# A change to a kernel

A Trainium2 kernel in raw Bass. Each change is traced through the code before it is run; then its result is given, and at the end why.

## The inputs

The reference program's inputs, by name, type and shape:

~~~text
L0_attn_u: float32 [4, 1024, 256]
L0_attn_in_w: float32 [256, 768]
L0_attn_in_b: float32 [768]
L0_attn_short_w: float32 [768, 3]
L0_attn_short_b: float32 [768]
L0_attn_mlp_w1: float32 [3, 64]
L0_attn_mlp_b1: float32 [64]
L0_attn_mlp_w2: float32 [64, 64]
L0_attn_mlp_b2: float32 [64]
L0_attn_mlp_w3: float32 [64, 64]
L0_attn_mlp_b3: float32 [64]
L0_attn_mlp_wo: float32 [64, 256]
L0_attn_freq: float32 [1, 64]
L0_attn_filt_bias: float32 [256]
L0_attn_out_w: float32 [256, 256]
L0_attn_out_b: float32 [256]
L0_ffn_w1: float32 [1024, 256]
L0_ffn_b1: float32 [1024]
L0_ffn_w2: float32 [256, 1024]
L0_ffn_b2: float32 [256]
L0_c: float32 [4, 256]
L0_wmod: float32 [256, 1536]
L1_attn_Wq: float32 [256, 1024]
L1_attn_Wk: float32 [256, 256]
L1_attn_Wv: float32 [256, 256]
L1_attn_Wo: float32 [1024, 256]
L1_ffn_Wr: float32 [256, 8]
L1_ffn_br: float32 [8]
L1_ffn_W1: float32 [8, 256, 256]
L1_ffn_b1: float32 [8, 256]
L1_ffn_W2: float32 [8, 256, 256]
L1_ffn_b2: float32 [8, 256]
L1_c: float32 [4, 256]
L1_wmod: float32 [256, 1536]
~~~

## The kernel

This version passes the check below. Parts that the changes do not touch are left out, as marked.

~~~python
from contextlib import ExitStack
import numpy as np
import concourse.bass as bass
from concourse import mybir
F32 = mybir.dt.float32
F32R = mybir.dt.float32r
U32 = mybir.dt.uint32
ALU = mybir.AluOpType
ACT = mybir.ActivationFunctionType
AX = mybir.AxisListType.X
P = 128
B, L, D = 4, 1024, 256
NT = L // P
ND = D // P
HALF = 512
NHALF = L // HALF
EPS = 1e-5
S = 256
NB = L // S
ST = S // P
FILT = 64
EMB = 3
INNER = 3 * D
FFN_TURN = 5
FFN_LOW = 4
HID = 1024
NH1 = HID // P
HEADS, KV, HD = 16, 4, 64
GQ = HEADS // KV
QCOL, KCOL, VCOL = 0, HEADS * HD, (HEADS + KV) * HD
QKV = (HEADS + 2 * KV) * HD
TURNS = 4 + 2 * (KV - 1)
SCALE = HD ** -0.5
MASKED = -1e30
QRING = 2
PRING = 8
EXPERTS, TOPK = 8, 2
E_ORDER = (4, 2, 5, 3, 0, 1)
PAIRS = ((0, 1), (1, 1), (0, 2), (1, 2), (0, 0), (0, 3), (1, 3), (2, 2), (2, 3), (3, 3))
POOL_PAIRS = ((1, 1), (1, 2), (1, 3), (2, 2))
DVE_PAIRS = tuple(p for p in PAIRS if p not in POOL_PAIRS)
LN_FFN, LN_ATT, LN_MOE, LN_NEXT = range(4)
NLOADED = 16
PI_DOWN = 3.1415925
TWO_PI_HI = 6.28125
TWO_PI_LO = float(2 * np.pi - 6.28125)
ROUND = float(1.5 * 2 ** 23)
def shape_constants():
# ... lines 49 to 66 left out
    rope = np.tile(np.stack([cos.T, sin.T], axis=1), (P // (HD // 2), 1, 1))
    c = lambda a: np.ascontiguousarray(a, dtype=np.float32)
    return {"fwd": c(fwd), "inv": c(inv), "zT": c(z.T), "decay": c(decay), "rope": c(rope)}
def adaln_hyena_binffn_gqa_moe(nc, d, out, gate_scratch, kf_scratch, q_scratch, k_scratch, scratch):
    es = ExitStack()
    with es:
        def sb(name, shape, dt=F32, stack=es):
            return stack.enter_context(nc.sbuf_tensor(name, shape, dt))
        def sem(name):
            return es.enter_context(nc.semaphore(name))
# ... lines 77 to 99 left out
        escale = sb("escale", [P, 2, D])
# ... lines 101 to 103 left out
        var = sb("var", [P, NT])
        rstd = sb("rstd", [P, NT])
        hT = sb("hT", [P, 2, ND, L], F32R)
        hfull = sb("hfull", [P, 2, HALF])
        hrow = sb("hrow", [P, NT, D])
        tmp = sb("tmp", [P, 2, 2, D])
        zT = tmp[0:EMB, :, :, :].rearrange("p a b n -> p (a b n)")
        gabs, gsgn = hfull[0:B, 0, :], hfull[0:B, 1, :]
        with ExitStack() as a:
# ... lines 113 to 149 left out
        with ExitStack() as a:
            with ExitStack() as a3:
# ... lines 152 to 155 left out
                k2 = sb("k2", [HD + 1, 2, L], F32R, a3)
                v1 = sb("v1", [P, KV, NT, HD + 1], F32, a3)
                pT = sb("pT", [P, PRING, HALF], F32, a3)
                split = sb("split", [P, 2, 2, HALF], F32R, a3)
                orow = sb("orow", [P, NT, P], F32, a3)
                mx = sb("mx", [P, 2, NT], F32, a3)
                nm = sb("nm", [P, 2, NT], F32, a3)
                nmr = sb("nmr", [NT, 2, P], F32R, a3)
                den = sb("den", [P, 2, 4], F32, a3)
        with ExitStack() as a:
# ... lines 166 to 177 left out
            topi = sb("topi", [1, 8], U32, a)
        def turned(k):
            n = k if k < 4 else 2 + k % 2
            return oT[:, 2 * n:2 * n + 2, :].rearrange("p a n -> p (a n)").rearrange("p (k n) -> p k n", n=HALF)
        def split_of(k):
            if k in (2,) or k >= 4:
                return split[:, :, :, :]
            at = 4 * (k % 3)
            return pT[:, at:at + 4, :].bitcast(F32R).rearrange("p (a e) n -> p a e n", a=2)
        ps = es.enter_context(nc.psum_tensor("ps", [P, 8, HALF], F32))
        bar = sem("bar")
        go = {e: sem("go_" + e) for e in ("tensor", "vector", "scalar", "gpsimd")}
        weights_stored = sem("weights_stored")
        stored = sem("stored")
        names = ["loaded", "loaded_filter", "loaded_c", "loaded_windows", "const_made", "filter_angle",
                 "filter_sine", "kern_done", "kf_done", "abs_done", "silu_done", "gate_rows", "gate_stored",
                 "mod_picked", "x_loaded", "x_next_loaded", "gates_loaded", "gates_mixed", "var_done",
                 "rstd_done", "hrow_done", "hT_done", "bias_added", "tap_made", "tap_done", "edge_done", "conv_done", "vx_done",
                 "vrow_done", "prod_done", "y_dve", "y_pool", "yv_done", "gelu_done", "g_lo_done", "h_lo_done",
                 "w1_split", "sgn_done", "raw_used", "loaded_raw", "l0_loaded", "rope_a", "rope_done", "rope_hi", "rope_lo",
                 "rope_stored0", "rope_stored1", "first_loaded", "q_loaded0", "q_loaded1", "k_loaded0", "k_loaded1",
                 "v_done", "nm_done", "nmr_done", "m_loaded0", "m_loaded1",
                 "exp_done", "masked_done", "o_done", "oT_done", "top_done", "w1_loaded0", "w1_loaded1",
                 "expert_loaded0", "expert_loaded1", "egelu_done", "x_done"]
        s = {}
# ... lines 203 to 209 left out
        def m_loaded(u):
            return s[f"m_loaded{u % QRING}"], 16 * (u // QRING + 1)
        def q_loaded(u):
            return s[f"q_loaded{u % QRING}"], 48 * (u // QRING + 1)
        def k_loaded(g):
            return s[f"k_loaded{g % 2}"], 48 * (g // 2 + 1)
        def rope_stored(k):
            return s[f"rope_stored{k % 2}"], 16 * (k // 2 + 1)
        class Banks:
            def __init__(self):
                self.reset()
            def reset(self):
                self.at, self.uses, self.frees, self.owner, self.chunk = 0, [0] * 8, [0] * 8, [None] * 8, {}
            def take(self, pe, key, n=1, until=None, at=None):
                if at is None:
                    while self.at % n:
# ... lines 226 to 241 left out
            def wait(self, eng, key):
                b, use = self.chunk[key]
                eng.wait_ge(ready[b], use)
                return b
        banks = {"setup": Banks(), "batch": Banks()}
        def part_ends(eng, name):
            eng.drain().then_inc(bar, 1)
            eng.wait_ge(go[name], 1)
            eng.sem_clear(go[name])
        def tapped(e):
            return {0: x0[:, e % ND, :], 1: x1[:, :], 2: vx[:, e % ND, :]}[e // ND]
        block = es.enter_context(nc.Block())
        @block.tensor
        def _(pe):
            mm, tr = nc.tensor.matmul, nc.tensor.transpose
            def split_mm(o, lhs, rhs, tiles):
                pairs = [(a, c, q) for q in range(tiles) for a, c in ((0, 0), (0, 1), (1, 0))]
                for n, (a, c, q) in enumerate(pairs):
                    i = mm(o, lhs(a, q), rhs(c, q), start=n == 0, stop=n == len(pairs) - 1)
                return i
            def sign_mm(o, lhs, rhs, pairs):
                for n, (a, q) in enumerate(pairs):
                    i = mm(o, lhs(a, q), rhs(a, q), start=n == 0, stop=n == len(pairs) - 1)
                return i
# ... lines 266 to 322 left out
            def normed(k, h):
                for dt in range(ND):
                    b = bk.take(pe, ("ln", k, h, dt), until=(s["hT_done"], (k * NHALF + h) * ND + dt + 1))
                    for u in range(4):
                        t = 4 * h + u
                        if dt == 0:
                            pe.wait_ge(s["hrow_done"], k * NT + t + 1)
                        i = tr(ps[:, b, u * P:(u + 1) * P], hrow[:, t, dt * P:(dt + 1) * P], ident[:, :])
                    i.then_inc(ready[b], 1)
# ... lines 332 to 335 left out
            def h_ready(k, h):
                pe.wait_ge(s["h_lo_done"], (k * NHALF + h + 1) * ND)
            def project(k, col):
                for e in range(2):
                    b = bk.take(pe, ("rope", k, e), until=(s["rope_a"], 2 * k + e + 1))
                    h, c = k % 2 if k >= 4 else k // 2, col + e * P
                    split_mm(ps[:, b, :], lambda a, q: wqkv[:, a, q, c:c + P],
                             lambda a, q: hT[:, a, q, h * HALF:(h + 1) * HALF], ND).then_inc(ready[b], 1)
            def project_values(h):
                for t in range(4 * h, 4 * h + 4, 2):
                    b = bk.take(pe, ("v", t), until=(s["v_done"], t // 2 + 1))
                    for u in range(2):
                        i = split_mm(ps[:, b, u * KV * HD:(u + 1) * KV * HD],
                                     lambda a, q: hT[:, a, q, (t + u) * P:(t + u + 1) * P],
                                     lambda a, q: wqkv[:, a, q, VCOL:QKV], ND)
                    i.then_inc(ready[b], 1)
            def score_rows(u, i):
                g, r, n = u // GQ, u % QRING, (i + 1) * P
                b = bk.take(pe, ("rows", u, i), 1 if n <= HALF else 2)
                if u == 0 and i == 0:
                    pe.wait_ge(s["first_loaded"], 16 * 6)
                elif i == (0 if u else 4):
                    pe.wait_ge(*q_loaded(u))
                    if u % GQ == 0:
                        pe.wait_ge(*k_loaded(g))
                for c in range(0, n, HALF):
                    e = min(n, c + HALF)
                    q = mm(ps[:, b + c // HALF, 0:e - c], qhh[:, r, i * P:(i + 1) * P], khl[:, g % 2, c:e],
                           start=True, stop=True)
                q.then_inc(ready[b], 1)
            def turn_maxima(u):
                b = bk.take(pe, ("nm", u), until=(s["nmr_done"], u + 1))
                pe.wait_ge(s["nm_done"], u + 1)
                tr(ps[0:NT, b, 0:P], nm[:, u % 2, :], ident[:, :]).then_inc(ready[b], 1)
            def score_cols(u, c, j):
                g, r = u // GQ, u % QRING
                lo, hi = max(c * HALF, j * P), (c + 1) * HALF
                b = bk.take(pe, ("cols", u, c, j), until=(s["exp_done"], 12 * u + 4 * c + j + 1))
                if c == 0 and j == 0:
                    pe.wait_ge(*m_loaded(u))
                mm(ps[:, b, 0:hi - lo], khl[:, g % 2, j * P:(j + 1) * P], qhh[:, r, lo:hi], start=True, stop=False)
                mm(ps[:, b, 0:hi - lo], k2[:, g % 2, j * P:(j + 1) * P], q2[:, r, lo:hi], start=False, stop=True)\
                    .then_inc(ready[b], 1)
            def values(u, c, i, b):
                g = u // GQ
                if i == 0 and u == 0:
                    pe.wait_ge(s["v_done"], NT // 2)
                pe.wait_ge(s["masked_done"], NT * u + i + 1)
                for j in range(i + 1):
                    lo = max(c * HALF, j * P)
                    slot = (12 * u + 4 * c + j) % PRING
                    q = mm(ps[:, b, (i % 4) * (HD + 1):(i % 4 + 1) * (HD + 1)],
                           pT[:, slot, i * P - lo:(i + 1) * P - lo], v1[:, g, j, :],
                           start=j == 0, stop=j == i)
                return q
            def turn_outputs(w):
                for h in range(NHALF):
                    b = bk.take(pe, ("o", w, h), until=(s["oT_done"], NHALF * w + h + 1))
                    pe.wait_ge(s["o_done"], 4 * w + 2 + h + 1)
                    for u in range(4):
                        i = tr(ps[:, b, u * P:(u + 1) * P], orow[:, 4 * h + u, :], ident[:, :])
                    i.then_inc(ready[b], 1)
            def gated_rows(dt):
                pe.wait_ge(s["vx_done"], dt + 1)
                for h in range(NHALF):
                    b = bk.take(pe, ("vrow", dt, h), until=(s["vrow_done"], dt * NHALF + h + 1), at=2 * dt + h)
                    for u in range(4):
                        i = tr(ps[:, b, u * P:(u + 1) * P], vx[:, dt, (4 * h + u) * P:(4 * h + u + 1) * P],
                               ident[:, :])
                    i.then_inc(ready[b], 1)
            def up_rows(n, e):
                for h in range(NHALF):
                    b = bk.take(pe, ("up", n, h), until=(s["conv_done"], n + 1), at=(2 * n + 4 * (n // 4)) % 8 + h)
                    split_mm(ps[:, b, :], lambda a, q: in_w[:, a, q, e * P:(e + 1) * P],
                             lambda a, q: hT[:, a, q, h * HALF:(h + 1) * HALF], ND).then_inc(ready[b], 1)
            def spectra(j):
                pe.wait_ge(s["vrow_done"], NHALF * (ND - 1) + j // 2 + 1)
                b = bk.take(pe, ("vf", j), 2, at=2 * j)
                for c in range(2):
                    for f in range(ST):
                        for q in range(ST):
                            i = mm(ps[:, b + c, f * D:(f + 1) * D], fwd[:, q, (ST * c + f) * P:(ST * c + f + 1) * P],
                                   vrow[:, ST * j + q, :], start=q == 0, stop=q == ST - 1)
                i.then_inc(ready[b], 1)
            def inverse(ip):
                pe.wait_ge(s["y_dve"], DVE_PAIRS.index((3, 3) if ip else (0, 0)) + 1)
                pe.wait_ge(s["y_pool"], POOL_PAIRS.index((2, 2) if ip else (1, 1)) + 1)
                for dt in range(ND):
                    b = bk.take(pe, ("y", ip, dt))
                    for u in range(2):
                        blk = 2 * ip + u
                        for q in range(2 * ST):
                            i = mm(ps[:, b, u * S:(u + 1) * S], Yf[:, blk, q // ST, q % ST, dt * P:(dt + 1) * P],
                                   inv[:, q, :], start=q == 0, stop=q == 2 * ST - 1)
                    i.then_inc(ready[b], 1)
            def long_out(h):
                pe.wait_ge(s["yv_done"], ND * (h + 1))
                for t in range(4 * h, 4 * h + 4, 2):
                    b = bk.take(pe, ("out0", t))
                    for u in range(2):
                        for q in range(ND):
                            i = mm(ps[:, b, u * D:(u + 1) * D], x0[:, q, (t + u) * P:(t + u + 1) * P], out_w[:, q, :],
                                   start=q == 0, stop=q == ND - 1)
                    i.then_inc(ready[b], 1)
            def route():
                h_ready(LN_MOE, 0)
                b = bk.take(pe, ("router",))
                split_mm(ps[0:1, b, 0:EXPERTS], lambda a, q: hT[:, a, q, 0:1], lambda a, q: wr[:, a, q, :], ND)\
                    .then_inc(ready[b], 1)
            with pe.Fori(0, B):
# ... lines 446 to 467 left out
                for t in range(0, NT, 2):
                    b = bk.take(pe, ("ffn2", t))
                    for u in range(2):
                        if u == 0 and t % 4 == 0:
                            pe.wait_ge(s["g_lo_done"], NH1 * (t // 4 + 1))
                        i = sign_mm(ps[:, b, u * D:(u + 1) * D],
                                    lambda a, q: gT[:, a, q, (t + u) * P:(t + u + 1) * P],
                                    lambda a, q: sgn2[:, q, :], [(a, q) for q in range(NH1) for a in range(2)])
                    i.then_inc(ready[b], 1)
                normed(LN_ATT, 0)
                h_ready(LN_ATT, 0)
                project(0, KCOL)
                project(1, QCOL)
                normed(LN_ATT, 1)
                project_values(0)
                h_ready(LN_ATT, 1)
                project(2, KCOL)
                project(3, QCOL)
                project_values(1)
                for i in range(NT):
                    score_rows(0, i)
                turn_maxima(0)
# ... lines 490 to 556 left out
        def _(act):
            A = nc.scalar.activation
# ... lines 559 to 565 left out
            A(sgn1[:, :, :], x[:, :, :].rearrange("p t n -> p (t n)").rearrange("p (q n) -> p q n", q=ND), ACT.Sign)\
                .then_inc(s["sgn_done"], 1)
            A(sgn2[:, :, :], w2T[:, :, :], ACT.Sign).then_inc(s["sgn_done"], 1)
            act.drain()
            A(w2T[:, :, :], w2T[:, :, :], ACT.Abs).then_inc(s["abs_done"], 1)
# ... lines 571 to 577 left out
            A(alpha2[:, :], ps[:, b, 0:D], ACT.Copy, scale=1.0 / HID).then_inc(freed[b], 1)
            def normed(k, h, mod):
                for dt in range(ND):
                    n = (k * NHALF + h) * ND + dt
                    b = bk.wait(act, ("ln", k, h, dt))
                    if n >= 2:
                        act.wait_ge(s["h_lo_done"], n - 1)
                    args = {"bias": mod[:, 0, dt:dt + 1], "scale": mod[:, 1, dt:dt + 1]}
                    A(hfull[:, n % 2, :], ps[:, b, :], ACT.Identity, **args)
                    A(hT[:, 0, dt, h * HALF:(h + 1) * HALF], ps[:, b, :], ACT.Identity, **args)\
                        .then_inc(s["hT_done"], 1)
# ... lines 589 to 591 left out
            part_ends(act, "scalar")
            bk = banks["batch"]
            def high(k):
                act.wait_ge(s["rope_done"], k + 1)
                if k >= 3:
                    act.wait_ge(*rope_stored({3: 0, 4: 2}.get(k, k - 1)))
                A(split_of(k)[:, 0], turned(k)[:, 0:2, :], ACT.Copy).then_inc(s["rope_hi"], 1)
            def turn_maxima(u):
                b = bk.wait(act, ("nm", u))
                if u >= 2:
                    act.wait_ge(*m_loaded(u - 2))
                A(nmr[:, u % 2, :], ps[0:NT, b, 0:P], ACT.Copy).then_inc(s["nmr_done"], 1)
            def exps(u, c, j):
                n = 12 * u + 4 * c + j
                lo = max(c * HALF, j * P)
                b = bk.wait(act, ("cols", u, c, j))
                if (c, j) == (0, 0) and u:
                    bk.wait(act, ("pv", u - 1, 1))
                if (c, j) == (1, PRING - 4):
                    bk.wait(act, ("pv", u, 0))
                A(pT[:, n % PRING, 0:(c + 1) * HALF - lo], ps[:, b, 0:(c + 1) * HALF - lo], ACT.Exp, scale=SCALE)\
                    .then_inc(s["exp_done"], 1)
            def value_rows(h):
                for t in range(4 * h, 4 * h + 4, 2):
                    b = bk.wait(act, ("v", t))
                    A(v1[:, :, t:t + 2, 0:HD].rearrange("p g t n -> p t g n"),
                      ps[:, b, :].rearrange("p (t g n) -> p t g n", t=2, g=KV), ACT.Copy).then_inc(s["v_done"], 1)
            def turn_outputs(w):
                act.wait_ge(s["rope_lo"], 4 if w < 4 else TURNS)
                for h in range(NHALF):
                    b = bk.wait(act, ("o", w, h))
                    A(oT[:, w, h * HALF:(h + 1) * HALF], ps[:, b, :], ACT.Copy).then_inc(s["oT_done"], 1)
            def gated_rows(dt):
                for h in range(NHALF):
                    b = bk.wait(act, ("vrow", dt, h))
                    A(vrow[:, 4 * h:4 * h + 4, dt * P:(dt + 1) * P],
                      ps[:, b, :].rearrange("p (t n) -> p t n", t=4), ACT.Copy).then_inc(s["vrow_done"], 1)
            with act.Fori(0, B):
                act.wait_ge(s["tap_made"], 1)
                for n, e in enumerate(E_ORDER):
# ... lines 632 to 636 left out
                    for h in range(NHALF):
                        b = bk.wait(act, ("up", n, h))
                        A(dst[:, h * HALF:(h + 1) * HALF], ps[:, b, :], ACT.Identity, scale=short_w[:, e, 2:3],
                          bias=tap_b[:, e:e + 1]).then_inc(s["tap_done"], 1)
                gated_rows(1)
                act.wait_ge(s["mod_picked"], 1)
                act.wait_ge(weights_stored, 16 * 4)
                normed(LN_FFN, 0, modb[:, 0, 2:4])
                for h in range(NHALF):
                    for n in range(NH1):
# ... lines 647 to 652 left out
                        A(gfull[:, m % 4, :], ps[:, b, :], ACT.Gelu, scale=alpha1[:, n:n + 1],
                          bias=ffn_b1[:, n:n + 1]).then_inc(s["gelu_done"], 1)
                for h in range(NHALF):
                    normed(LN_ATT, h, modb[:, 1, 0:2])
                high(0)
                high(1)
                value_rows(0)
                high(2)
                high(3)
                value_rows(1)
                turn_maxima(0)
                for u in range(HEADS):
                    w = u + 1
# ... lines 666 to 681 left out
                for k in range(TOPK):
                    act.wait_ge(s[f"expert_loaded{k}"], 16 * 3)
                    for h in range(NHALF):
                        for n in range(ND):
                            b = bk.wait(act, ("moe1", k, h, n))
                            A(geT[:, k * ND + n, h * HALF:(h + 1) * HALF], ps[:, b, :], ACT.Gelu,
                              bias=b1e[:, k, n:n + 1]).then_inc(s["egelu_done"], 1)
                for h in range(NHALF):
                    normed(LN_NEXT, h, modn)
                part_ends(act, "scalar")
        @block.vector
        def _(dve):
            V = nc.vector
# ... lines 695 to 747 left out
            def stats(src, tiles):
                for t in tiles:
                    V.bn_stats(stat[:, t, :], src[:, t, :])
            def normed(k, h, src):
                four = slice(4 * h, 4 * h + 4)
                dve.drain()
                for t in range(4 * h, 4 * h + 4):
                    V.bn_aggr(mv[:, t, :], stat[:, t, :])
                dve.drain()
                V.tensor_scalar(var[:, four], mv[:, four, 1], EPS, None, ALU.add).then_inc(s["var_done"], 1)
                dve.wait_ge(s["rstd_done"], k * NHALF + h + 1)
                for t in range(4 * h, 4 * h + 4):
                    V.tensor_scalar(hrow[:, t, :], src[:, t, :], mv[:, t, 0:1], rstd[:, t:t + 1],
                                    ALU.subtract, ALU.mult).then_inc(s["hrow_done"], 1)
            def h_low(k, h):
                for dt in range(ND):
                    n = (k * NHALF + h) * ND + dt
                    cols = slice(h * HALF, (h + 1) * HALF)
                    dve.wait_ge(s["hT_done"], n + 1)
                    V.tensor_tensor(hT[:, 1, dt, cols], hfull[:, n % 2, :], hT[:, 0, dt, cols].bitcast(F32),
                                    ALU.subtract).then_inc(s["h_lo_done"], 1)
            def split(dst, src, done=None):
                V.tensor_copy(dst[0], src)
                dve.drain()
                i = V.tensor_tensor(dst[1], src, dst[0].bitcast(F32), ALU.subtract)
                if done is not None:
                    i.then_inc(done, 1)
            def pick_first(bi):
                V.tensor_copy(modn[:, :, :].rearrange("p k t -> p (k t)"),
                              modT[:, 0, 0:2, :, :].rearrange("p k t b -> p (k t) b")[:, :, bass.ds(bi, 1)]
                              .rearrange("p n b -> p (n b)")).then_inc(s["mod_picked"], 1)
            dve.wait_ge(s["loaded_raw"], 16 * 3)
            split([in_w[:, a, :, :] for a in range(2)], wraw[:, :, 0:INNER], s["raw_used"])
            split([wr[:, a, :, :] for a in range(2)], wr_raw[:, :, :])
            dve.wait_ge(s["loaded_raw"], 16 * 4)
            split([wqkv[:, a, :, :] for a in range(2)], wraw[:, :, :])
            dve.drain()
# ... lines 785 to 790 left out
                h_low(0, h)
            part_ends(dve, "vector")
            bk = banks["batch"]
            def add_to_x(name, h, gate, bias=0, norm_follows=True):
                if bias:
                    dve.wait_ge(s["bias_added"], NHALF * (bias - 1) + h + 1)
                for t in range(4 * h, 4 * h + 4, 2):
                    b = bk.wait(dve, (name, t))
                    r = (t // 2) % 2
                    V.tensor_tensor(tmp[:, r, :, :], ps[:, b, :].rearrange("p (t n) -> p t n", t=2),
                                    gate.unsqueeze(1).broadcast_to([P, 2, D]), ALU.mult).then_inc(freed[b], 1)
                    dve.drain()
                    V.tensor_tensor(x[:, t:t + 2, :], x[:, t:t + 2, :], tmp[:, r, :, :], ALU.add)
                    if norm_follows:
                        dve.drain()
                        stats(x, (t, t + 1))
                dve.drain()
            def rotate(k):
                cols = slice(0, HALF) if (k % 2 if k >= 4 else k // 2) == 0 else slice(HALF, L)
                for e in range(2):
                    b = bk.wait(dve, ("rope", k, e))
                    V.tensor_tensor(turned(k)[:, 2 * e:2 * e + 2, :], ps[:, b, :].unsqueeze(1).broadcast_to([P, 2, HALF]),
                                    rope[:, :, cols], ALU.mult).then_inc(s["rope_a"], 1)
            def low(k):
                dve.wait_ge(s["rope_hi"], k + 1)
                V.tensor_tensor(split_of(k)[:, 1], turned(k)[:, 0:2, :], split_of(k)[:, 0].bitcast(F32), ALU.subtract)\
                    .then_inc(s["rope_lo"], 1)
            def row_maxima(u, i):
                n = (i + 1) * P
                b = bk.wait(dve, ("rows", u, i))
                v = (ps[:, b:b + 2, :].rearrange("p a n -> p (a n)") if n > HALF else ps[:, b, :])[:, 0:n]
                V.tensor_tensor_reduce(out=v, in0=v, in1=mrow[:, L - n:L], scale=1.0, scalar=-3e38, op0=ALU.add,
                                       op1=ALU.max, accum_out=mx[:, u % 2, i:i + 1]).then_inc(freed[b], 1)
            def negate(u):
                dve.drain()
                V.tensor_scalar(nm[:, u % 2, :], mx[:, u % 2, :], -1.0, None, ALU.mult).then_inc(s["nm_done"], 1)
            def normalise(u, c):
                b = bk.wait(dve, ("pv", u, c))
                v = ps[:, b, 0:4 * (HD + 1)].rearrange("p (i n) -> p i n", n=HD + 1)
                V.reciprocal(den[:, c, :], v[:, :, HD])
                dve.drain()
                if u >= 2 and u % 2 == 0:
                    dve.wait_ge(s["oT_done"], u)
                V.tensor_tensor(orow[:, 4 * c:4 * c + 4, (u % 2) * HD:(u % 2 + 1) * HD], v[:, :, 0:HD],
                                den[:, c, :].unsqueeze(2).broadcast_to([P, 4, HD]), ALU.mult)\
                    .then_inc(s["o_done"], 1)
            def skip_and_gate(ip):
                for dt in range(ND):
                    b = bk.wait(dve, ("y", ip, dt))
                    cols = slice(ip * HALF, (ip + 1) * HALF)
                    V.scalar_tensor_tensor(out=vx[:, dt, cols], in0=vx[:, dt, cols], scalar=filt_b[:, dt:dt + 1],
                                           in1=ps[:, b, :], op0=ALU.mult, op1=ALU.add).then_inc(freed[b], 1)
                    dve.drain()
                    V.tensor_tensor(x0[:, dt, cols], vx[:, dt, cols], x0[:, dt, cols], ALU.mult)\
                        .then_inc(s["yv_done"], 1)
            with dve.Fori(0, B) as bi:
# ... lines 847 to 908 left out
                for h in range(NHALF):
                    for n in range(NH1):
# ... lines 911 to 916 left out
                        dve.drain()
                        V.tensor_tensor(gT[:, 1, n, cols], gfull[:, m % 4, :], gT[:, 0, n, cols].bitcast(F32),
                                        ALU.subtract).then_inc(s["g_lo_done"], 1)
                for h in range(NHALF):
                    add_to_x("ffn2", h, escale[:, 0, :], bias=2)
                    if h:
                        h_low(LN_ATT, 0)
                    normed(LN_ATT, h, x)
                rotate(0)
                h_low(LN_ATT, 1)
                rotate(1)
                low(0)
                low(1)
                rotate(2)
                rotate(3)
                low(2)
                low(3)
                for i in range(NT):
                    row_maxima(0, i)
                negate(0)
                for u in range(HEADS):
# ... lines 938 to 948 left out
                    if w < HEADS:
                        for i in range(3, NT):
                            row_maxima(w, i)
                        if w >= 2:
                            dve.wait_ge(s["nmr_done"], w - 1)
                        negate(w)
                    if k:
# ... lines 956 to 986 left out
        def _(pool):
            G = nc.gpsimd
# ... lines 989 to 998 left out
            def normed(k, h):
                four = slice(4 * h, 4 * h + 4)
                pool.wait_ge(s["var_done"], k * NHALF + h + 1)
                G.tensor_tensor(rstd[:, four], var[:, four], neghalf[:, four], ALU.pow).then_inc(s["rstd_done"], 1)
# ... lines 1003 to 1017 left out
            def add_bias(h, n):
                for t in range(4 * h, 4 * h + 4, 2):
                    q = G.tensor_tensor(x[:, t:t + 2, :], x[:, t:t + 2, :],
                                        terms[:, n, :].unsqueeze(1).broadcast_to([P, 2, D]), ALU.add)
                q.then_inc(s["bias_added"], 1)
            def normed_then_bias(k, h, n):
                normed(k, h)
                pool.wait_ge(s["hrow_done"], k * NT + 4 * h + 4)
                add_bias(h, n)
            def mask(u, c, j):
                pool.wait_ge(s["exp_done"], 12 * u + 4 * c + j + 1)
                v = pT[:, (12 * u + 4 * c + j) % PRING, 0:P]
                G.affine_select(out=v, in_=v, compare_op=ALU.is_ge, fill=0.0, base=0, pattern=[[1, P]],
                                channel_multiplier=-1).then_inc(s["masked_done"], 1)
            def rotate(k):
                pool.wait_ge(s["rope_a"], 2 * k + 2)
                r = turned(k)
                G.tensor_tensor(r[:, 0, :], r[:, 0, :], r[:, 3, :], ALU.subtract)
                G.tensor_tensor(r[:, 1, :], r[:, 1, :], r[:, 2, :], ALU.add).then_inc(s["rope_done"], 1)
            with pool.Fori(0, B):
# ... lines 1038 to 1071 left out
                pool.drain()
                G.memset(k2[HD:HD + 1, :, :].bitcast(F32), 1.0)
                pool.drain()
                for k in range(4):
                    rotate(k)
                for u in range(HEADS):
                    for j in range(4):
# ... lines 1079 to 1099 left out
        def _(sp):
# ... lines 1101 to 1129 left out
            sp.wait_ge(s["sgn_done"], 1)
            dma(x[:, :, :], d["x"][0].rearrange("(t p) n -> p t n", p=P)).then_inc(s["x_loaded"], 16)
            sp.wait_ge(s["raw_used"], 1)
            dma(wraw[:, :, :], d["wqkv"]).then_inc(s["loaded_raw"], 16)
            flat = {n: t for n, t in (("in_w", in_w[:, :, :, :].rearrange("p a q n -> p (a q n)")),
                                      ("sgn1", sgn1[:, :, :].rearrange("p q n -> p (q n)")),
                                      ("sgn2", sgn2[:, :, :].rearrange("p q n -> p (q n)")))}
            sp.wait_ge(s["sgn_done"], 2)
            for n in flat:
                dma(scratch[n], flat[n].bitcast(F32)).then_inc(weights_stored, 16)
            sp.wait_ge(s["kf_done"], 1)
            dma(kf_scratch, Kf[:, :, :, :, :].rearrange("p m c f n -> p (m c f n)")).then_inc(weights_stored, 16)
            sp.wait_ge(s["gate_stored"], 16)
            def clear():
                sp.wait_ge(bar, 4)
                sp.sem_clear(range(nums[0], nums[-1] + 1))
                sp.sem_clear(bar)
                for e in go:
                    sp.sem_inc(go[e], 1)
            clear()
            sp.sem_inc(stored, 16)
            with sp.Fori(0, B) as bi:
                sp.wait_ge(stored, 16)
                sp.sem_clear(stored)
                dma(x[:, :, :], d["x"][bass.ds(bi, 1), :, :].rearrange("a (t p) n -> p (a t) n", p=P))\
                    .then_inc(s["x_loaded"], 16)
                dma(gates[:, :, :].rearrange("p k n -> p (k n)"),
                    gate_scratch[bass.ds(bi, 1), :].broadcast_to([P, 4 * D])).then_inc(s["gates_loaded"], 16)
                def store(k):
                    sp.wait_ge(s["rope_lo"], k + 1)
                    if k in (0, 2):
                        to = k_scratch[:, :, k // 2 * HALF:(k // 2 + 1) * HALF]
                    else:
                        h, g = (k // 2, 0) if k < 4 else (k % 2, k // 2 - 1)
                        to = q_scratch[g % 2, :, :, h * HALF:(h + 1) * HALF]
                    dma(to, split_of(k).rearrange("p a e n -> p (a e) n").bitcast(F32))\
                        .then_inc(rope_stored(k)[0], 16)
                def load_key(g, cols, done):
                    one = k_scratch[g * 32:(g + 1) * 32, :, cols]
                    dma(khl[0:HD, g % 2, cols].bitcast(F32), one[:, 0:2]).then_inc(done, 16)
                    dma(khl[HD:P, g % 2, cols].bitcast(F32), one[:, 2:4]).then_inc(done, 16)
                    dma(k2[0:HD, g % 2, cols].bitcast(F32), one[:, 0:2]).then_inc(done, 16)
                def load_query(u, cols, done):
                    g, j, r = u // GQ, u % GQ, u % QRING
                    one = q_scratch[g % 2, j * 32:(j + 1) * 32, :, cols]
                    for half in (0, HD):
                        dma(qhh[half:half + HD, r, cols].bitcast(F32), one[:, 0:2]).then_inc(done, 16)
                    dma(q2[0:HD, r, cols].bitcast(F32), one[:, 2:4]).then_inc(done, 16)
                for h in range(NHALF):
                    cols = slice(h * HALF, (h + 1) * HALF)
                    store(2 * h)
                    store(2 * h + 1)
                    sp.wait_ge(*rope_stored(2 * h))
                    load_key(0, cols, s["k_loaded0"] if h else s["first_loaded"])
                    sp.wait_ge(*rope_stored(2 * h + 1))
                    load_query(0, cols, s["q_loaded0"] if h else s["first_loaded"])
                every = slice(0, L)
                for u in range(HEADS):
                    w, g = u + 1, u // GQ
                    sp.wait_ge(s["nmr_done"], u + 1)
                    dma(q2[HD:HD + 1, u % QRING, :].bitcast(F32), nmr[:, u % 2, :].bitcast(F32))\
                        .then_inc(m_loaded(u)[0], 16)
                    if w < HEADS:
                        if u:
                            sp.wait_ge(s["exp_done"], 12 * u)
                        if w % GQ == 0:
                            for k in range(2 * (w // GQ) + 2, 2 * (w // GQ) + 4):
                                sp.wait_ge(*rope_stored(k))
                        load_query(w, every, q_loaded(w)[0])
                    if u % GQ == 0 and g + 1 < KV:
                        load_key(g + 1, every, k_loaded(g + 1)[0])
                    if u % GQ == 1 and g + 1 < KV:
                        store(2 * g + 4)
                    if u % GQ == 2 and g + 1 < KV:
                        store(2 * g + 5)
                sp.wait_ge(s["top_done"], 1)
                chosen = [bass.ds(nc.sync.value_load(topi[0:1, k:k + 1], min_val=0, max_val=EXPERTS - 1), 1)
                          for k in range(TOPK)]
                for k, one in enumerate(chosen):
                    dma(w1e[:, k, :, :], d["W1"][one].rearrange("e p q n -> p (e q) n")).then_inc(s[f"w1_loaded{k}"], 16)
                for k, one in enumerate(chosen):
                    for dst, src in ((w2e[:, k, :, :], d["W2"][one].rearrange("e p q n -> p (e q) n")),
                                     (b1e[:, k, :], d["b1"][one].rearrange("e p q -> p (e q)")),
                                     (b2e[:, k, :], d["b2"][one, :].broadcast_to([P, D]))):
                        dma(dst, src, allow_slow_non_contiguous=True).then_inc(s[f"expert_loaded{k}"], 16)
                dma(xn[:, :, :], d["x"][bass.ds((bi + 1) % B, 1), :, :].rearrange("a (t p) n -> p (a t) n", p=P))\
                    .then_inc(s["x_next_loaded"], 16)
                banks["batch"].wait(sp, ("out1", NT - 2))
                sp.wait_ge(weights_stored, 16 * 4)
                for dst, src in ([(flat[n].bitcast(F32), scratch[n]) for n in flat]
                                 + [(Kf[:, :, :, :, :].rearrange("p m c f n -> p (m c f n)"), kf_scratch),
                                    (out_w[:, :, :], d["out_w"]), (fwd[:, :, :], d["fwd"][:, 0]),
                                    (inv[:, :, :], d["inv"])]):
                    dma(dst, src).then_inc(s["l0_loaded"], 16)
                sp.wait_ge(s["l0_loaded"], 16 * 7)
                sp.wait_ge(s["x_done"], 1)
                dma(out[bass.ds(bi, 1), :, :].rearrange("a (t p) n -> p (a t) n", p=P), x[:, :, :])\
                    .then_inc(stored, 16)
                clear()
            sp.wait_ge(stored, 16)
INPUTS = ["L0_attn_mlp_w1", "L0_attn_mlp_w2", "L0_attn_mlp_w3", "L0_attn_mlp_wo"]
def layouts(v):
    g = {n: np.ascontiguousarray(v[n]) for n in v}
    tiles = lambda a, n: np.ascontiguousarray(a.reshape(n, P, -1).transpose(1, 0, 2))
# ... lines 1234 to 1266 left out
def kernel(**inputs):
# ... lines 1268 to 1272 left out
    d = {n: nc.dram_tensor(f"in_{n}", a.shape, mybir.dt.from_np(a.dtype), kind="ExternalInput").ap()
         for n, a in arrays.items()}
    out = nc.dram_tensor("out", (B, L, D), F32, kind="ExternalOutput").ap()
    gate_scratch = nc.dram_tensor("gate_scratch", (B, 4 * D), F32, kind="Internal").ap()
    kf_scratch = nc.dram_tensor("kf_scratch", (P, NB * 2 * ST * D), F32, kind="Internal").ap()
    scratch = {n: nc.dram_tensor(f"{n}_scratch", (P, w), F32, kind="Internal").ap()
               for n, w in (("in_w", 2 * ND * INNER), ("sgn1", ND * HID), ("sgn2", NH1 * D))}
    q_scratch = nc.dram_tensor("q_scratch", (2, P, 4, L), F32, kind="Internal").ap()
    k_scratch = nc.dram_tensor("k_scratch", (P, 4, L), F32, kind="Internal").ap()
# ... lines 1282 to 1285 left out
~~~

## The check

Each version is built for the chip and then run in the instruction-level simulator with its race detector on. The run must end, and the outputs must be finite and agree with the reference within bounds. A version can fail by a data race, a semaphore race, a deadlock, NaN or inf, wrong values, a read of memory that it has not written, or a refusal by the build. The simulator fills memory that was never written with NaN and refuses most reads of bytes that still belong to an earlier tile.

## Change 1, to the kernel above

~~~diff
--- before.py
+++ after.py
@@ -32,7 +32,7 @@
 TURNS = 4 + 2 * (KV - 1)
 SCALE = HD ** -0.5
 MASKED = -1e30
-QRING = 2
+QRING = 3
 PRING = 8
 EXPERTS, TOPK = 8, 2
 E_ORDER = (4, 2, 5, 3, 0, 1)
@@ -104,9 +104,10 @@
         var = sb("var", [P, NT])
         rstd = sb("rstd", [P, NT])
         hT = sb("hT", [P, 2, ND, L], F32R)
-        hfull = sb("hfull", [P, 2, HALF])
         hrow = sb("hrow", [P, NT, D])
-        tmp = sb("tmp", [P, 2, 2, D])
+        work = sb("work", [P, 4, HALF])
+        hfull = work[:, 0:2, :]
+        tmp = work[:, 2:4, :].rearrange("p r (t n) -> p r t n", t=2)
         zT = tmp[0:EMB, :, :, :].rearrange("p a b n -> p (a b n)")
         gabs, gsgn = hfull[0:B, 0, :], hfull[0:B, 1, :]
         with ExitStack() as a:
@@ -156,7 +157,6 @@
                 k2 = sb("k2", [HD + 1, 2, L], F32R, a3)
                 v1 = sb("v1", [P, KV, NT, HD + 1], F32, a3)
                 pT = sb("pT", [P, PRING, HALF], F32, a3)
-                split = sb("split", [P, 2, 2, HALF], F32R, a3)
                 orow = sb("orow", [P, NT, P], F32, a3)
                 mx = sb("mx", [P, 2, NT], F32, a3)
                 nm = sb("nm", [P, 2, NT], F32, a3)
@@ -180,10 +180,20 @@
             n = k if k < 4 else 2 + k % 2
             return oT[:, 2 * n:2 * n + 2, :].rearrange("p a n -> p (a n)").rearrange("p (k n) -> p k n", n=HALF)
         def split_of(k):
-            if k in (2,) or k >= 4:
-                return split[:, :, :, :]
-            at = 4 * (k % 3)
-            return pT[:, at:at + 4, :].bitcast(F32R).rearrange("p (a e) n -> p a e n", a=2)
+            if k < 2:
+                whole = pT[:, 4 * k:4 * k + 4, :]
+            elif k % 2 == 0:
+                whole = hrow[:, :, :].rearrange("p t n -> p (t n)").rearrange("p (x n) -> p x n", x=4)
+            else:
+                whole = work[:, :, :]
+            return whole.bitcast(F32R).rearrange("p (a e) n -> p a e n", a=2)
+        def flat_split(k):
+            return split_of(k).rearrange("p a e n -> p (a e) n").bitcast(F32)
+        def stored_at(k):
+            if k in (0, 2):
+                return k_scratch[:, :, k // 2 * HALF:(k // 2 + 1) * HALF]
+            h, g = (k // 2, 0) if k < 4 else (k % 2, k // 2 - 1)
+            return q_scratch[g % 2, :, :, h * HALF:(h + 1) * HALF]
         ps = es.enter_context(nc.psum_tensor("ps", [P, 8, HALF], F32))
         bar = sem("bar")
         go = {e: sem("go_" + e) for e in ("tensor", "vector", "scalar", "gpsimd")}
@@ -194,9 +204,10 @@
                  "mod_picked", "x_loaded", "x_next_loaded", "gates_loaded", "gates_mixed", "var_done",
                  "rstd_done", "hrow_done", "hT_done", "bias_added", "tap_made", "tap_done", "edge_done", "conv_done", "vx_done",
                  "vrow_done", "prod_done", "y_dve", "y_pool", "yv_done", "gelu_done", "g_lo_done", "h_lo_done",
-                 "w1_split", "sgn_done", "raw_used", "loaded_raw", "l0_loaded", "rope_a", "rope_done", "rope_hi", "rope_lo",
-                 "rope_stored0", "rope_stored1", "first_loaded", "q_loaded0", "q_loaded1", "k_loaded0", "k_loaded1",
-                 "v_done", "nm_done", "nmr_done", "m_loaded0", "m_loaded1",
+                 "w1_split", "sgn_done", "raw_used", "loaded_raw", "l0_loaded", "rope_a", "rope_done", "rope_done_dve", "rope_hi",
+                 "rope_lo", "part_stored", "rest_stored", "rope_stored0", "rope_stored1", "first_loaded", "q_loaded0",
+                 "q_loaded1", "q_loaded2", "k_loaded0", "k_loaded1", "v_done", "nm_done", "nmr_done", "m_loaded0",
+                 "m_loaded1", "m_loaded2",
                  "exp_done", "masked_done", "o_done", "oT_done", "top_done", "w1_loaded0", "w1_loaded1",
                  "expert_loaded0", "expert_loaded1", "egelu_done", "x_done"]
         s = {}
@@ -214,7 +225,9 @@
         def k_loaded(g):
             return s[f"k_loaded{g % 2}"], 48 * (g // 2 + 1)
         def rope_stored(k):
-            return s[f"rope_stored{k % 2}"], 16 * (k // 2 + 1)
+            return s[f"rope_stored{k % 2}"], 16 * (k // 2 - 1)
+        def rope_sum(k):
+            return (s["rope_done_dve"], k // 2 + 1) if k in (1, 3) else (s["rope_done"], k // 2 + 1 if k < 4 else k - 1)
         class Banks:
             def __init__(self):
                 self.reset()
@@ -470,20 +483,21 @@
                     for u in range(2):
                         if u == 0 and t % 4 == 0:
                             pe.wait_ge(s["g_lo_done"], NH1 * (t // 4 + 1))
+                        if (t, u) == (NT - 2, 1):
+                            normed(LN_ATT, 0)
                         i = sign_mm(ps[:, b, u * D:(u + 1) * D],
                                     lambda a, q: gT[:, a, q, (t + u) * P:(t + u + 1) * P],
                                     lambda a, q: sgn2[:, q, :], [(a, q) for q in range(NH1) for a in range(2)])
                     i.then_inc(ready[b], 1)
-                normed(LN_ATT, 0)
                 h_ready(LN_ATT, 0)
                 project(0, KCOL)
                 project(1, QCOL)
                 normed(LN_ATT, 1)
-                project_values(0)
                 h_ready(LN_ATT, 1)
                 project(2, KCOL)
                 project(3, QCOL)
-                project_values(1)
+                for h in range(NHALF):
+                    project_values(h)
                 for i in range(NT):
                     score_rows(0, i)
                 turn_maxima(0)
@@ -592,9 +606,11 @@
             part_ends(act, "scalar")
             bk = banks["batch"]
             def high(k):
-                act.wait_ge(s["rope_done"], k + 1)
-                if k >= 3:
-                    act.wait_ge(*rope_stored({3: 0, 4: 2}.get(k, k - 1)))
+                act.wait_ge(*rope_sum(k))
+                if k in (4, 5):
+                    act.wait_ge(s["rest_stored"], 16 * 4)
+                elif k >= 6:
+                    act.wait_ge(*rope_stored(k - 2))
                 A(split_of(k)[:, 0], turned(k)[:, 0:2, :], ACT.Copy).then_inc(s["rope_hi"], 1)
             def turn_maxima(u):
                 b = bk.wait(act, ("nm", u))
@@ -607,10 +623,15 @@
                 b = bk.wait(act, ("cols", u, c, j))
                 if (c, j) == (0, 0) and u:
                     bk.wait(act, ("pv", u - 1, 1))
+                if (u, c, j) == (0, 0, 0):
+                    act.wait_ge(s["rest_stored"], 16 * 2)
                 if (c, j) == (1, PRING - 4):
                     bk.wait(act, ("pv", u, 0))
                 A(pT[:, n % PRING, 0:(c + 1) * HALF - lo], ps[:, b, 0:(c + 1) * HALF - lo], ACT.Exp, scale=SCALE)\
                     .then_inc(s["exp_done"], 1)
+            def store_rest(k):
+                act.wait_ge(s["rope_lo"], k + 1)
+                nc.scalar.dma_start(stored_at(k)[32:P], flat_split(k)[32:P]).then_inc(s["rest_stored"], 16)
             def value_rows(h):
                 for t in range(4 * h, 4 * h + 4, 2):
                     b = bk.wait(act, ("v", t))
@@ -656,10 +677,12 @@
                     normed(LN_ATT, h, modb[:, 1, 0:2])
                 high(0)
                 high(1)
-                value_rows(0)
                 high(2)
+                store_rest(0)
                 high(3)
-                value_rows(1)
+                store_rest(1)
+                for h in range(NHALF):
+                    value_rows(h)
                 turn_maxima(0)
                 for u in range(HEADS):
                     w = u + 1
@@ -791,10 +814,10 @@
                 h_low(0, h)
             part_ends(dve, "vector")
             bk = banks["batch"]
-            def add_to_x(name, h, gate, bias=0, norm_follows=True):
+            def add_to_x(name, h, gate, bias=0, norm_follows=True, tiles=None):
                 if bias:
                     dve.wait_ge(s["bias_added"], NHALF * (bias - 1) + h + 1)
-                for t in range(4 * h, 4 * h + 4, 2):
+                for t in tiles or range(4 * h, 4 * h + 4, 2):
                     b = bk.wait(dve, (name, t))
                     r = (t // 2) % 2
                     V.tensor_tensor(tmp[:, r, :, :], ps[:, b, :].rearrange("p (t n) -> p t n", t=2),
@@ -811,6 +834,12 @@
                     b = bk.wait(dve, ("rope", k, e))
                     V.tensor_tensor(turned(k)[:, 2 * e:2 * e + 2, :], ps[:, b, :].unsqueeze(1).broadcast_to([P, 2, HALF]),
                                     rope[:, :, cols], ALU.mult).then_inc(s["rope_a"], 1)
+            def turn_and_add(k):
+                dve.drain()
+                r = turned(k)
+                V.tensor_tensor(r[:, 0, :], r[:, 0, :], r[:, 3, :], ALU.subtract)
+                V.tensor_tensor(r[:, 1, :], r[:, 1, :], r[:, 2, :], ALU.add).then_inc(s["rope_done_dve"], 1)
+                dve.drain()
             def low(k):
                 dve.wait_ge(s["rope_hi"], k + 1)
                 V.tensor_tensor(split_of(k)[:, 1], turned(k)[:, 0:2, :], split_of(k)[:, 0].bitcast(F32), ALU.subtract)\
@@ -917,18 +946,21 @@
                         dve.drain()
                         V.tensor_tensor(gT[:, 1, n, cols], gfull[:, m % 4, :], gT[:, 0, n, cols].bitcast(F32),
                                         ALU.subtract).then_inc(s["g_lo_done"], 1)
-                for h in range(NHALF):
-                    add_to_x("ffn2", h, escale[:, 0, :], bias=2)
-                    if h:
-                        h_low(LN_ATT, 0)
-                    normed(LN_ATT, h, x)
+                add_to_x("ffn2", 0, escale[:, 0, :], bias=2)
+                normed(LN_ATT, 0, x)
+                add_to_x("ffn2", 1, escale[:, 0, :], bias=2, tiles=(4,))
+                h_low(LN_ATT, 0)
+                add_to_x("ffn2", 1, escale[:, 0, :], bias=2, tiles=(6,))
+                normed(LN_ATT, 1, x)
                 rotate(0)
+                rotate(1)
                 h_low(LN_ATT, 1)
-                rotate(1)
+                turn_and_add(1)
                 low(0)
                 low(1)
                 rotate(2)
                 rotate(3)
+                turn_and_add(3)
                 low(2)
                 low(3)
                 for i in range(NT):
@@ -1072,7 +1104,7 @@
                 pool.drain()
                 G.memset(k2[HD:HD + 1, :, :].bitcast(F32), 1.0)
                 pool.drain()
-                for k in range(4):
+                for k in (0, 2):
                     rotate(k)
                 for u in range(HEADS):
                     for j in range(4):
@@ -1155,15 +1187,14 @@
                     .then_inc(s["x_loaded"], 16)
                 dma(gates[:, :, :].rearrange("p k n -> p (k n)"),
                     gate_scratch[bass.ds(bi, 1), :].broadcast_to([P, 4 * D])).then_inc(s["gates_loaded"], 16)
+                def store_part(k):
+                    sp.wait_ge(s["rope_lo"], k + 1)
+                    dma(stored_at(k)[0:32], flat_split(k)[0:32]).then_inc(s["part_stored"], 16)
+                def store_rest(k):
+                    dma(stored_at(k)[32:P], flat_split(k)[32:P]).then_inc(s["rest_stored"], 16)
                 def store(k):
                     sp.wait_ge(s["rope_lo"], k + 1)
-                    if k in (0, 2):
-                        to = k_scratch[:, :, k // 2 * HALF:(k // 2 + 1) * HALF]
-                    else:
-                        h, g = (k // 2, 0) if k < 4 else (k % 2, k // 2 - 1)
-                        to = q_scratch[g % 2, :, :, h * HALF:(h + 1) * HALF]
-                    dma(to, split_of(k).rearrange("p a e n -> p (a e) n").bitcast(F32))\
-                        .then_inc(rope_stored(k)[0], 16)
+                    dma(stored_at(k), flat_split(k)).then_inc(rope_stored(k)[0], 16)
                 def load_key(g, cols, done):
                     one = k_scratch[g * 32:(g + 1) * 32, :, cols]
                     dma(khl[0:HD, g % 2, cols].bitcast(F32), one[:, 0:2]).then_inc(done, 16)
@@ -1177,31 +1208,37 @@
                     dma(q2[0:HD, r, cols].bitcast(F32), one[:, 2:4]).then_inc(done, 16)
                 for h in range(NHALF):
                     cols = slice(h * HALF, (h + 1) * HALF)
-                    store(2 * h)
-                    store(2 * h + 1)
-                    sp.wait_ge(*rope_stored(2 * h))
+                    store_part(2 * h)
+                    sp.wait_ge(s["part_stored"], 16 * (2 * h + 1))
                     load_key(0, cols, s["k_loaded0"] if h else s["first_loaded"])
-                    sp.wait_ge(*rope_stored(2 * h + 1))
+                    store_part(2 * h + 1)
+                    sp.wait_ge(s["part_stored"], 16 * (2 * h + 2))
                     load_query(0, cols, s["q_loaded0"] if h else s["first_loaded"])
                 every = slice(0, L)
                 for u in range(HEADS):
-                    w, g = u + 1, u // GQ
+                    g = u // GQ
                     sp.wait_ge(s["nmr_done"], u + 1)
+                    if u >= QRING:
+                        sp.wait_ge(s["exp_done"], 12 * (u - QRING + 1))
                     dma(q2[HD:HD + 1, u % QRING, :].bitcast(F32), nmr[:, u % 2, :].bitcast(F32))\
                         .then_inc(m_loaded(u)[0], 16)
-                    if w < HEADS:
-                        if u:
-                            sp.wait_ge(s["exp_done"], 12 * u)
-                        if w % GQ == 0:
-                            for k in range(2 * (w // GQ) + 2, 2 * (w // GQ) + 4):
-                                sp.wait_ge(*rope_stored(k))
-                        load_query(w, every, q_loaded(w)[0])
+                    if u == 0:
+                        store_rest(2)
+                        store_rest(3)
+                        sp.wait_ge(s["rest_stored"], 16 * 4)
                     if u % GQ == 0 and g + 1 < KV:
                         load_key(g + 1, every, k_loaded(g + 1)[0])
                     if u % GQ == 1 and g + 1 < KV:
                         store(2 * g + 4)
                     if u % GQ == 2 and g + 1 < KV:
                         store(2 * g + 5)
+                        for k in (2 * g + 4, 2 * g + 5):
+                            sp.wait_ge(*rope_stored(k))
+                    for w in ((1, 2) if u == 0 else (u + 2,)):
+                        if w < HEADS:
+                            if w >= QRING:
+                                sp.wait_ge(s["exp_done"], 12 * (w - QRING + 1))
+                            load_query(w, every, q_loaded(w)[0])
                 sp.wait_ge(s["top_done"], 1)
                 chosen = [bass.ds(nc.sync.value_load(topi[0:1, k:k + 1], min_val=0, max_val=EXPERTS - 1), 1)
                           for k in range(TOPK)]
~~~

### Trace

1. The diff in order.
   - `QRING` 2→3: the `q_loaded` and `m_loaded` indices; the `qhh` and `q2` rings by their use (declarations left out).
   - `hfull` and `tmp` become views of `work`; `split` goes.
   - `split_of`: k=0,1 in `pT`, even k≥2 in `hrow`, odd k≥3 in `work`. `flat_split` and `stored_at` are new.
   - Semaphores: `rope_done_dve`, `part_stored`, `rest_stored`, `q_loaded2`, `m_loaded2`; new counts in `rope_stored` and `rope_sum`.
   - PE: `normed(LN_ATT, 0)` moves inside the last ffn2 chunk; `project_values` moves later.
   - ACT: new waits in `high` and `exps`; `store_rest` DMAs of partitions 32:128; `value_rows` later.
   - DVE: `tiles=`, `turn_and_add` for k=1,3, new order. Pool: `rotate` only for 0 and 2.
   - SP: partitions 0:32 stored first, the rest later; reordered head loop.

2. Space: `split` was 2·2·512·4 = 8192 bytes. One more `qhh` and one more `q2` slot of 1024·4 add 8192. `hfull` + `tmp` = 4096 + 4096 = `work`. The printed net growth is zero.

3. Shapes. `hrow` is 8·256 = 2048 elements, viewed as 4×512; `work` is 4×512. Both match the old `[2,2,512]`. `tmp` as `[P,2,2,256]` and `hfull` as `[P,2,512]` keep their shapes. `turn_and_add` has two SBUF inputs starting at partition 0, which is legal for VectorE.

4. Counts in `rope_sum`. k=0 → `rope_done` 1 and k=2 → 2, matching Pool's (0,2). k=4 → 3 and k=9 → 8, that is 2 + 6 later rotations. k=1 → `rope_done_dve` 1, k=3 → 2. `rope_stored(4)` = 16·1 and `rope_stored(8)` = 16·3; k=5,7,9 mirror them. All agree.

5. Can `high(2)` overwrite `hrow` while PE transposes it? ACT's earlier `normed(LN_ATT, 1)` waits on each `("ln", k, h, dt)`, raised by the last transpose. Can `high(3)` overwrite `hfull` before `h_low(LN_ATT, 1)` reads it? It waits for `rope_done_dve` 2, raised in `turn_and_add(3)` after `h_low` and a drain. `low(3)` writes `tmp`, last used by DVE before several drains. Both close.

6. Deadlock in the prologue? PE in ffn2 t=6, u=1 waits for `hrow_done` of half 0, which DVE raises after tiles 0 and 2, needing only ffn2 t=0,2. DVE then takes tile 4, runs `h_low(LN_ATT, 0)` (ACT needs the transposes, already issued), then tile 6. ACT's `store_rest(0)` needs `rope_lo` 1, which DVE reaches after `rope_hi` 1 and `turn_and_add(1)`. `high(2)` needs Pool `rotate(2)`, hence `rope_a` 6, after `low(1)`, which needs `rope_hi` 2, already given. No cycle appears.

7. DRAM sources. Head 0 reads `q_scratch` rows 0:32 and `k_scratch` rows 0:32, stored by `store_part` and waited at 16, 32, 48, 64 one at a time. Heads 1, 2 and key g=1 read rows 32 and up; SP waits `rest_stored` 64 first. All four rest DMAs are included, so the total is unambiguous.

8. `rest_stored` at its intermediate value. Increments: ACT's `store_rest(0)` and `store_rest(1)`, 16 each; SP's `store_rest(2)` and `store_rest(3)`, 16 each. Reader: `if (u, c, j) == (0, 0, 0): act.wait_ge(s["rest_stored"], 16 * 2)`, meant to protect `pT`, the source of DMAs 0 and 1. Can SP's pair arrive before that wait is met?
   - SP issues them after `nmr_done` 1 and after issuing the `m_loaded(0)` DMA. `nmr_done` 1 is raised by ACT's `turn_maxima(0)`, which follows the *issue* of DMAs 0 and 1, not their completion.
   - `exps(0,0,0)` needs `score_cols(0,0,0)`, which needs `m_loaded(0)` complete. SP need not wait for that before issuing 2 and 3, so their increments are concurrent with the wait.
   - Before issuing 2 and 3, SP waits on `part_stored`, which counts only its own DMAs. No printed SP line waits on `rest_stored` before them.
   - So 32 can consist of DMA 2 plus DMA 0, or of partial engine counts of all four, with DMA 1 still reading `pT[:, 4:8]`.

   The Trainium skill's DMA page states that DMAs in flight sharing one semaphore can satisfy a wait before the intended one has landed, and that neither queue nor engine orders completions. Left-out ACT lines cannot hold SP back before these issues unless `nmr_done` does, and that raise is printed. Nothing closes this.

9. Compare other shared counts: `first_loaded` waits for its full 96; `expert_loaded` for its full 48; `loaded_raw` 48 has its fourth DMA held by `raw_used`. `q_loaded(3)` = 96 on ring slot 0 is issued only after `exp_done` 12, past head 0's wait. `m_loaded(3)` is gated by `exp_done` 12 likewise. `rest_stored` alone has an ungated intermediate wait.

10. Head loop. The old code at u=4 waited `exp_done` 48 before `load_key(2)` refilled `khl` and `k2` slot 0. Now at u=4 the waits before `load_key` are `nmr_done` 5 and `exp_done` 24; u=3 waited 36 for w=5. Head 3 also reads slot 0 in `score_cols(3, …)`. Does `nmr_done` 5 imply those reads are done? It follows PE's `turn_maxima(4)`; MATMULs complete in program order, so it does if PE issues that transpose after all head-3 score columns. That order is left out, so a data race here is possible but unproven.

11. Slot reuse of queries: w=3 at u=1 waits `exp_done` 12, w=15 at u=13 waits 156; each ends the slot's previous head. The store/load order (2, store 4, 3, store 5, 4) is the old one, so no new cycle shows. `high(4)` overwriting `hrow` waits `rest_stored` 64, and SP issued those after `part_stored` 64, which covers partitions 0:32 too.

12. Weighing: step 8 is met first, at head 0 of the first batch, and rests on printed lines: a wait for 32 that increments from two queues can meet. On timing the value may well come from the intended DMAs, but the missing order exists on every schedule. Step 10's possible data race on `khl` and `k2` comes later. The forecast is a semaphore race on `rest_stored`.

Verdict before the run: it fails with a semaphore race (chance of passing: 14 in 100).

### Result

The version failed with a semaphore race.

~~~text
SemaphoreRace: Activation (I-3212) waits for semaphore $154 rest_stored >= 32, which can be met by Activation (I-3195) (incremented it to 16), Activation (I-3199) (incremented it to 32) and also by SP (I-5441) (incremented it to 48), SP (I-5442) (incremented it to 64): on hardware the wait may pass after either.
~~~

## Trying a fix

Step 8 found it: I-3195 and I-3199 are ACT's rest DMAs 0 and 1, I-5441 and I-5442 SP's 2 and 3. The repair can order SP's pair after the counted 32; a wait before `store_rest(2)` does so and keeps later totals of 64.

~~~diff
--- before.py
+++ after.py
@@ -1224,4 +1224,5 @@
                         .then_inc(m_loaded(u)[0], 16)
                     if u == 0:
+                        sp.wait_ge(s["rest_stored"], 16 * 2)
                         store_rest(2)
                         store_rest(3)
~~~

SP's increments to 48 and 64 now follow both increments that ACT's wait for 32 counts, so neither can stand in for them. ACT issues its pair before raising `nmr_done` 1, and SP's new wait depends on nothing later, so no deadlock follows. Semaphores and space are unchanged. The remaining risk is step 10: `load_key(2)` may refill `khl` and `k2` slot 0 before head 3's reads end, depending on left-out PE order. Chance of passing: 83 in 100.

The patched version passed the check.

The run confirms the cause and that the new wait brings no deadlock; the patched version was not run on a chip. The patch cures the fault, because SP's pair is now ordered after both increments that ACT's wait counts. It gives up the overlap of stores 2 and 3 with ACT's two stores still in flight. A semaphore for each queue's pair would also close the fault and keep that overlap.

## Why change 1 failed

The Trainium skill's DMA page gives the rule: DMAs in flight that share a semaphore can satisfy an intermediate wait before the intended transfer has landed.

Before the change SP waited on `rope_stored(0)` and `rope_stored(1)` before it issued the `m_loaded(0)` DMA, which the first exponentials need, so both stores had finished reading `pT`.

On a chip an early pass could let `exps` overwrite `pT` still being stored to `k_scratch` or `q_scratch`: harm is possible there, not run.

The trace in hindsight. Step 8 decided it: it found both writers of the shared count and the lack of a wait by SP before its pair. Step 9 rightly set this wait apart from the other shared counts.

Step 10 rested on left-out PE lines. Its counts recompute: 48 in the old code at u=4, now `nmr_done` 5 with 24, and 36 at u=3. The patched version keeps those lines and the detector raised nothing there, so the doubt is settled for the simulator only. Step 6's finding of no cycle, and the step 5 reuse of `hrow` and `work`, are likewise consistent with that pass.

To carry over. When a change makes several DMAs raise one semaphore, from one queue or from two, check every wait below the full total: unless the later DMAs are issued only after that wait is met, or after the increments that it counts have arrived, each group needs its own semaphore, or the wait must count them all.
